# Cross-attention layer followed by a top-2 mixture-of-experts feed-forward layer

A Trainium2 kernel in raw Bass, and a series of changes to it. Each change is traced through the code, then its result is given.

The kernel runs eight batches of cross-attention with 16 heads, normalises the result, picks two of eight experts per token, and then runs 39 expert tiles of 128 rows each. Float32 operands are split into a high and a low float16 half, and `three` sums three of the four partial products in PSUM. Pool scatters routing entries into `table` and gathers token rows into four `xg` buffers. For each tile PE transposes and multiplies, ScalarE applies Silu and copies the high half of `xsT`, and VectorE computes the other halves and scales the result into one of two `yt` buffers. Every engine follows its own stream, and counted semaphores such as `z_full`, `silu_done`, `h_low`, `y_full`, `y_done` and `y_added` order the accesses to shared buffers.

## The inputs

The reference program's inputs, by name, type and shape:

~~~text
x: float32 [8, 256, 256]
ctx_1024: float32 [8, 120, 256]
g_xattn: float32 [1]
g_ffn: float32 [1]
L0_xattn_w_q: float32 [256, 1024]
L0_xattn_w_kv: float32 [256, 2048]
L0_xattn_w_out: float32 [1024, 256]
L0_xattn_b_out: float32 [256]
L0_ffn_W1: float32 [8, 1024, 256]
L0_ffn_W2: float32 [8, 256, 1024]
L0_ffn_Wr: float32 [8, 256]
~~~

## The kernel

This version passes the check below. Parts that the changes do not touch are left out, as marked.

~~~python
from contextlib import ExitStack
import numpy as np
import concourse.bass as bass
from concourse import mybir
ALU = mybir.AluOpType
ACT = mybir.ActivationFunctionType
AX = mybir.AxisListType
F32 = mybir.dt.float32
F16 = mybir.dt.float16
I32 = mybir.dt.int32
U32 = mybir.dt.uint32
RMAX = bass.bass_isa.ReduceOp.max
P = 128
B, N, D = 8, 256, 256
M = 120
HEADS, DH = 16, 64
INNER = HEADS * DH
E, DFF = 8, 1024
T = B * N
KC = D // P
NT = N // P
TT = T // P
PAIRS = HEADS // 2
GH = 4
GROUPS = NT * HEADS // GH
IC = INNER // P
FC = DFF // P
TOPK = 2
TILES = TOPK * T // P + E - 1
BLOCKS = T // P
XG = 4
EPS = 1e-5
W2_EARLY, W2_LATE = (0, 1, 2, 3), (4, 6, 7, 5)
POOL_LOW = {4: 3, 5: 3, 6: 3}
UP_W = 2.0 ** 14
UP_X = 2.0 ** 10
DOWN_Q = 2.0 ** -18
DOWN_KV = 2.0 ** -23
UP_H = 2.0 ** 6
LN_UP_P = float(np.log(4096.0))
EXPONENT = 0x7F800000
UP_W_OVER = float((2 * 127 + 14) << 23)
RSQRT_MAGIC = float(0x5F3759DF)
JOBS = [
# ... lines 45 to 54 left out
HIGH_STEPS = (0, 3, 3, 7)
SUM_STEPS = (3, 4, 5, 6)
ROUTE_STEPS = (4, 7)
PROLOGUE_JOBS = [(0, 0, n, "n") for n in ("XT", "Ka", "Kb", "Va", "Vb", "Q0", "Q1", "Q2", "Q3")]
EPILOGUE_JOBS = [(8, 0, "X2T0", "p"), (9, 0, "LG0", "p"), (9, 0, "OT1a", "p"), (9, 0, "OT1b", "p"), (10, 0, "RK0", "p"),
                 (10, 0, "PJ1", "p"), (11, 0, "X2T1", "p"), (12, 0, "LG1", "p"), (13, 0, "RK1", "p")]
JOB_BANKS = 3
HAS_HIGH = ("XT", "K", "V", "Q", "OT")
# ... lines 63 to 73 left out
    def of(self, step, *places):
        return [j for p in places or (0,) for j in self.steps.get((step, p), [])]
def batch_jobs(b, prev, nxt):
    jobs = [j for j in JOBS if (j[3] != "p" or prev) and (j[3] != "n" or nxt)]
    if not prev:
        return Jobs(jobs, len(PROLOGUE_JOBS), len(PROLOGUE_JOBS))
    high = sum(j[2].startswith(HAS_HIGH) for j in JOBS)
    first = len(PROLOGUE_JOBS) + sum(j[3] != "p" for j in JOBS)
    first_high = len(PROLOGUE_JOBS) + sum(j[3] != "p" and j[2].startswith(HAS_HIGH) for j in JOBS)
    return Jobs(jobs, (b - 1) * len(JOBS) + first, (b - 1) * high + first_high)
def epilogue_jobs():
    last = batch_jobs(B - 1, True, False)
    return Jobs(EPILOGUE_JOBS, last.k_end, last.h_end)
def run_batches(eng, body):
    body(0, 0, False, True)
    with eng.Fori(0, (B - 2) // 2) as i:
        body(i * 2 + 1, 1, True, True)
        body(i * 2 + 2, 0, True, True)
    body(B - 1, (B - 1) % 2, True, False)
def run_tiles(eng, step):
    step(0, 0, 1, 0, True, False)
    step(1, 1, 2, 0, False, False)
    with eng.Fori(0, (TILES - 3) // XG) as i:
        for j in range(XG):
            step(i * XG + 2 + j, j % 2, (3 + j) % XG, i + (3 + j) // XG, False, False)
    step(TILES - 1, (TILES - 1) % 2, None, None, False, True)
class Chain:
    def __init__(self, eng, sem):
        self.eng, self.sem, self.base, self.n = eng, sem, 0, 0
    def link(self, ins, constant=None):
        self.n += 1
        ins.then_inc(self.sem, 1)
        count = self.base + self.n
        if constant is not None and not isinstance(count, int):
            count = self.eng.to_reg(count)
            self.eng.wait_ge(constant, 1)
        self.eng.wait_ge(self.sem, count)
def build(nc, x, ctxT, wq, wkv, wo, bo, gx, gf, w1, w2, wr, out, xn2_dram, table):
    ctx = ExitStack()
    with ctx:
        def sem(name):
            return ctx.enter_context(nc.semaphore(name))
        def sb(name, shape, dt, scope=ctx):
            return scope.enter_context(nc.sbuf_tensor(name, shape, dt))
# ... lines 118 to 157 left out
        def heads(i):
            qT[i] = sb(f"qT{i}", [P, 2, PAIRS, N], F16, att)
            kT[i] = sb(f"kT{i}", [P, 2, PAIRS, 2 * M], F16, att)
            v[i] = sb(f"v{i}", [M, 2, HEADS, DH + 1], F16, att)
# ... lines 162 to 209 left out
        xg = [sb(f"xg{i}", [P, D], F32) for i in range(XG)]
        xsT = [sb(f"xsT{i}", [P, 2, KC, P], F16) for i in range(2)]
        hf = [sb(f"hf{i}", [P, DFF], F32) for i in range(2)]
        hT = [sb(f"hT{i}", [P, 2, FC, P], F16) for i in range(2)]
        yt = [sb(f"yt{i}", [P, D], F32) for i in range(2)]
        raw = w1s[:].rearrange("p e s k f -> p (e s k f)").bitcast(F32)
        raw_kv = raw[:, 0:4096].rearrange("p (k n) -> p k n", k=KC)
        raw_q = raw[:, 4096:6144].rearrange("p (k n) -> p k n", k=KC)
        raw_o = raw[:, 6144:8192].rearrange("p (k n) -> p k n", k=IC)
        raw_ctx = raw[:, 8192:8192 + KC * B * M].rearrange("p (k n) -> p k n", k=KC)
        x_all = [s[:].rearrange("p (t d) -> p t d", d=D) for s in stage]
        def pb(name):
            return ctx.enter_context(nc.psum_tensor(name, [P, 512], F32))
        s_bank = [pb(f"s_bank{i}") for i in range(2)]
        t_bank = pb("t_bank")
        o_bank = [pb(f"o_bank{i}") for i in range(2)]
        j_bank = [pb(f"j_bank{i}") for i in range(JOB_BANKS)]
        z_bank = o_bank
        const_done = sem("const_done")
        raw_in = [sem(f"raw_in{i}") for i in range(4)]
        small_in = sem("small_in")
        x_all_in = [sem(f"x_all_in{i}") for i in range(2)]
        xin_in = sem("xin_in")
        xres_in = [sem(f"xres_in{i}") for i in range(NT)]
        zero_done = sem("zero_done")
        amax_done = sem("amax_done")
        allmax_done = sem("allmax_done")
        scales_done = sem("scales_done")
        tanh_done = sem("tanh_done")
        router_scaled = sem("router_scaled")
        w_high = sem("w_high")
        w_low = sem("w_low")
        dve_chain = sem("dve_chain")
# ... lines 243 to 272 left out
        stage_low = sem("stage_low")
        w2_in = [sem(f"w2_in{e}") for e in range(E)]
        amc_summed = sem("amc_summed")
        amc_maxed = sem("amc_maxed")
        w2_low_pool = sem("w2_low_pool")
        blk_done = sem("blk_done")
        found_in = sem("found_in")
        found_T = sem("found_T")
        tables_done = sem("tables_done")
        rows_done = sem("rows_done")
        xg_in = [sem(f"xg_in{i}") for i in range(XG)]
        xs_full = sem("xs_full")
        xs_high = sem("xs_high")
        xs_low = sem("xs_low")
        z_full = sem("z_full")
        silu_done = sem("silu_done")
        h_high = sem("h_high")
        h_low = sem("h_low")
        y_full = sem("y_full")
        y_done = sem("y_done")
        y_added = sem("y_added")
        x2_out = [sem(f"x2_out{i}") for i in range(NT)]
        x_v = x.rearrange("(t p) d -> p t d", p=P)
        x_b = x.rearrange("(b t p) d -> b p t d", t=NT, p=P)
        out_t = out.rearrange("(t p) d -> t p d", p=P)
        x_t = x.rearrange("(t p) d -> t p d", p=P)
        xn2_t = xn2_dram.rearrange("(t p) d -> t p d", p=P)
        table_b = table.rearrange("(b r) c -> b (r c)", r=P)
        w1_v = w1.rearrange("e p k f -> e p (k f)")
        w2_v = w2.rearrange("e p c d -> e p (c d)")
        def w1_part(e, part, c):
            return w1s[:, bass.ds(e, 1), part].rearrange("p e k f -> p (e k f)")[:, c:c + 512]
        def w2_part(e, part, c):
            return w2s[:, e, part].rearrange("p c d -> p (c d)")[:, c:c + 512]
        w2_raw = [w2s[:, 4 + e].rearrange("p s c d -> p (s c d)").bitcast(F32) for e in range(4)]
        w2_raw += [t[:] for t in (*stage, *land)]
        SPLITS = ((raw_ctx, ctxs, 0), (raw_kv, wkvs, 1), (raw_q, wqs, 2), (raw_o, wos, 3))
        block = ctx.enter_context(nc.Block())
        @block.sync
        def _(sp):
# ... lines 313 to 320 left out
            for i in range(2):
                sp.dma_start(xn2_dram[T + 64 * i:T + 64 * i + 64, :], x2[1][64 * i:64 * i + 64, :]).then_inc(xn2_out[i], 16)
            sp.wait_ge(const_done, 9)
            sp.dma_start(table_b[0:P, :], pad[:].rearrange("p r c -> p (r c)")).then_inc(table_in, 16)
            sp.dma_start(table_b[P:P + 1, :], pad[0:1].rearrange("p r c -> p (r c)")).then_inc(table_in, 16)
            sp.wait_ge(xn_done, 1)
            sp.dma_start(stage[0][:], w1_v[0]).then_inc(stage_in[0], 16)
            def store(b, nt):
                sp.dma_start(out_t[bass.ds(b * 2 + nt, 1)].rearrange("a p d -> p (a d)"), x2[nt][:]).then_inc(x2_out[nt], 16)
            def store_norm(b, nt):
                sp.wait_ge(xn2_done, b * 2 + nt + 1)
                sp.dma_start(xn2_t[bass.ds(b * 2 + nt, 1)].rearrange("a p d -> p (a d)"), xn2[nt][:]).then_inc(xn2_out[nt], 16)
            def body(b, parity, prev, nxt):
                jobs = batch_jobs(b, prev, nxt)
                if prev:
                    sp.wait_ge(job_free, jobs.k0)
                    store(b - 1, 0)
                sp.dma_start(xres[0][:], x_t[bass.ds(b * 2, 1)].rearrange("a p d -> p (a d)")).then_inc(xres_in[0], 16)
                if prev:
                    store_norm(b - 1, 0)
                    sp.wait_ge(job_free, jobs.at["PJ1"][1] + 1)
                    store(b - 1, 1)
                if not nxt:
                    for e in range(4):
                        sp.dma_start(w2_raw[e], w2_v[e]).then_inc(w2_in[e], 16)
                sp.dma_start(xres[1][:], x_t[bass.ds(b * 2 + 1, 1)].rearrange("a p d -> p (a d)")).then_inc(xres_in[1], 16)
                if prev:
                    store_norm(b - 1, 1)
                    sp.wait_ge(stage_low, b * 4)
                if nxt:
                    sp.dma_start(stage[1 - parity][:], w1_v[bass.ds(b + 1, 1)].rearrange("a p n -> p (a n)")).then_inc(
                        stage_in[1 - parity], 16)
                else:
# ... lines 354 to 369 left out
        def _(pool):
            def load_x(b):
                if b:
                    pool.wait_ge(xn_done, b)
                pool.dma_start(xin[:], x_b[b]).then_inc(xin_in, 16)
            load_x(0)
            pool.memset(ident[:], 0.0).then_inc(pool_chain, 1)
            pool.memset(upper[:], 1.0).then_inc(pool_chain, 1)
            pool.memset(ones[:], 1.0).then_inc(const_done, 1)
            pool.iota(iota8[:], [[1, E]], base=0, channel_multiplier=0,
                      allow_small_or_imprecise_dtypes=True).then_inc(const_done, 1)
            pool.iota(token[:], [[P, TT]], base=0, channel_multiplier=1,
                      allow_small_or_imprecise_dtypes=True).then_inc(const_done, 1)
            pool.iota(seg[:], [[T, E]], base=0, channel_multiplier=0,
                      allow_small_or_imprecise_dtypes=True).then_inc(const_done, 1)
            pool.iota(row_id[:], [[0, 1]], base=0, channel_multiplier=1,
                      allow_small_or_imprecise_dtypes=True).then_inc(const_done, 1)
            pool.iota(tile_id[:], [[1, TILES + 1]], base=0, channel_multiplier=0,
                      allow_small_or_imprecise_dtypes=True).then_inc(const_done, 1)
            pool.memset(pad[:], 0.0).then_inc(pool_chain, 1)
            pool.wait_ge(pool_chain, 3)
            pool.iota(pad[:, :, 0], [[1, P]], base=T, channel_multiplier=0,
                      allow_small_or_imprecise_dtypes=True).then_inc(const_done, 1)
            pool.affine_select(out=ident[:], in_=ident[:], compare_op=ALU.not_equal, fill=1.0, base=0,
                               pattern=[[-1, P]], channel_multiplier=1).then_inc(const_done, 1)
            pool.affine_select(out=upper[:], in_=upper[:], compare_op=ALU.is_gt, fill=0.0, base=0,
                               pattern=[[1, P]], channel_multiplier=-1).then_inc(const_done, 1)
            pool.wait_ge(amax_done, 4)
            pool.partition_all_reduce(amax_all[:], amax[:], P, RMAX).then_inc(allmax_done, 1)
# ... lines 399 to 402 left out
            def residual(m):
                pool.wait_ge(xres_in[m % 2], 16 * (m // 2 + 1))
                if m == 0:
                    pool.wait_ge(tanh_done, 2)
                pool.tensor_tensor(xres[m % 2][:], xres[m % 2][:], bout[:], ALU.add).then_inc(xb_done, 1)
            def norm_scale(m):
                c, y, a, sc, sh = (ln_b[m % 2][:, k:k + 1] for k in (0, 1, 2, 3, 4))
                pool.wait_ge(ln2_start, m + 1)
                for _ in range(3):
                    chain.link(pool.tensor_scalar(a, y, y, c, ALU.mult, ALU.mult))
                    chain.link(pool.tensor_scalar(a, a, -0.5, 1.5, ALU.mult, ALU.add))
                    chain.link(pool.tensor_tensor(y, y, a, ALU.mult))
                chain.link(pool.tensor_scalar(sc, y, UP_X, None, ALU.mult))
                chain.link(pool.tensor_scalar(a, mv2[m % 2][:, 0:1], -1.0, None, ALU.mult))
                pool.tensor_tensor(sh, a, sc, ALU.mult).then_inc(ln2_done, 1)
            def scatter(m):
                pool.wait_ge(route_done, m + 1)
                if m == 0:
                    pool.wait_ge(table_in, 32)
                for k in range(TOPK):
                    if m or k:
                        pool.wait_ge(scattered, 16 * (m * TOPK + k))
                    if k == 0:
                        pool.sem_inc(slots_free, 1)
                    pool.indirect_dma_start(out=table[:], out_offset=bass.IndirectOffsetOnAxis(slot[m % 2][:, k:k + 1], 0),
                                            in_=entry[m % 2][:, k, :], in_offset=None).then_inc(scattered, 16)
            def reduce_stage(q):
                pool.wait_ge(amc_done, q + 1)
                pool.partition_all_reduce(amc_all[q % 2][:], amc[q % 2][:], P, RMAX).then_inc(amc_reduced, 1)
            def split_low(q, chunks):
                for k in chunks:
                    pool.wait_ge(stage_high, 4 * q + k + 1)
                    c = 512 * k
                    chunk = stage[q % 2][:, c:c + 512]
                    chain.link(pool.tensor_scalar(chunk, chunk, upw[q % 2][:], None, ALU.mult))
                    pool.tensor_tensor(w1_part(q, 1, c), chunk, w1_part(q, 0, c), ALU.subtract).then_inc(stage_low, 1)
            def reduce_w2(late):
                g = slice(4 * late, 4 * late + 4)
                if not late:
                    pool.wait_ge(amc_maxed, 1)
                pool.wait_ge(amc_summed, 1 + late)
                pool.partition_all_reduce(amc2_all[:, g].rearrange("p e k -> p (e k)"), amc2[:, g].rearrange("p e k -> p (e k)"),
                                          P, RMAX).then_inc(amc_reduced, 1)
# ... lines 446 to 469 left out
            pool.wait_ge(blk_done, 1)
            pool.wait_ge(scattered, 16 * TT * TOPK)
            pool.indirect_dma_start(out=found[0:TILES, :], out_offset=None, in_=table_b,
                                    in_offset=bass.IndirectOffsetOnAxis(blk[0:TILES, :], 0)).then_inc(found_in, 16)
            reduce_w2(True)
            def gather(t):
                if t >= XG:
                    pool.wait_ge(xs_full, t - XG + 1)
                pool.indirect_dma_start(out=xg[t % XG][:], out_offset=None, in_=xn2_dram[:],
                                        in_offset=bass.IndirectOffsetOnAxis(row_of[:, t:t + 1], 0)).then_inc(xg_in[t % XG], 16)
            pool.wait_ge(rows_done, 1)
            for i in range(NT):
# ... lines 482 to 502 left out
        def _(act):
# ... lines 504 to 507 left out
            act.wait_ge(small_in, 64)
            nc.scalar.activation(wrs[:], wrs[:], ACT.Copy, scale=1.0 / UP_X).then_inc(router_scaled, 1)
            nc.scalar.activation(tg[:], tg[:], ACT.Tanh).then_inc(tanh_done, 1)
            act.wait_ge(scales_done, 1)
            for src, dst, i in SPLITS:
                for k in range(src.shape[1]):
                    nc.scalar.activation(dst[:, 0, k, :], src[:, k, :], ACT.Copy,
                                         scale=up[:, i:i + 1]).then_inc(w_high, 1)
            def job(j, par):
                name, k, bank, h = j
# ... lines 518 to 521 left out
                if name == "XT":
                    nc.scalar.activation(xnT[:, 0].rearrange("p k n -> p (k n)"), src[:], ACT.Copy).then_inc(job_high, 1)
                elif name[0] == "K":
                    c = 4 * (name == "Kb")
# ... lines 526 to 530 left out
                elif name[0] == "V":
                    c = 8 * (name == "Vb")
                    nc.scalar.activation(v[par][:, 0, c:c + 8, 0:DH], src[0:M, :].rearrange("p (h d) -> p h d", d=DH),
                                         ACT.Copy, scale=DOWN_KV).then_inc(job_high, 1)
                elif name[0] == "Q":
                    c = 2 * int(name[1])
                    nc.scalar.activation(qT[par][:, 0, c:c + 2, :], src[:].rearrange("p (c n) -> p c n", c=2),
                                         ACT.Copy, scale=DOWN_Q).then_inc(job_high, 1)
                else:
                    c = 4 * (name[3] == "b")
                    nc.scalar.activation(oT[:, 0, c:c + 4, :], src[:].rearrange("p (c n) -> p c n", c=4),
                                         ACT.Copy).then_inc(job_high, 1)
            def pT_split(g, s):
                act.wait_ge(pT_full, g + 1)
                nc.scalar.activation(pT[s % 2][:, 0], t_bank[0:M, :].rearrange("p (h n) -> p h n", h=GH),
                                     ACT.Copy).then_inc(pT_high, 1)
            def exps(g, s, prev):
                act.wait_ge(bias_done, g + 1)
                if prev or s >= 2:
                    act.wait_ge(pT_full, g - 1)
                for h in range(GH):
                    ins = nc.scalar.activation(pr[s % 2][:, h, :], s_bank[s % 2][:, h * M:(h + 1) * M], ACT.Exp,
                                               bias=ebias[s % 2][:, h:h + 1], scale=logit_scale[:])
                ins.then_inc(exp_done, 1)
            for j in Jobs(PROLOGUE_JOBS, 0, 0).of(0):
                job(j, 0)
            def gate_ratio(b, nt):
                act.wait_ge(mask_done, b * 2 + nt + 1)
                nc.scalar.activation(ratio[nt][:, 0:1], top[nt][:, 0:1], ACT.Exp, bias=top[nt][:, 1:2],
                                     scale=-1.0).then_inc(ratio_done, 1)
            def norm_x(b):
                count = (b + 1) * 16 if isinstance(b, int) else act.to_reg((b + 1) * 16)
                act.wait_ge(xn_done, 1)
                act.wait_ge(xin_in, count)
                for t in range(NT):
                    ins = nc.scalar.activation(xn[:, t, :], xin[:, t, :], ACT.Identity, scale=ln_scale[:, bass.ds(b * 2 + t, 1)],
                                               bias=ln_shift[:, bass.ds(b * 2 + t, 1)])
                ins.then_inc(xn_done, 1)
            def norm2(b, nt):
                act.wait_ge(ln2_done, b * 2 + nt + 1)
                act.wait_ge(xn2_out[nt], b * 16 + 16)
                nc.scalar.activation(xn2[nt][:], x2[nt][:], ACT.Identity, scale=ln_b[nt][:, 3:4],
                                     bias=ln_b[nt][:, 4:5]).then_inc(xn2_done, 1)
            def stage_sum(q, par, k):
                if k == 0:
                    act.wait_ge(stage_in[par], q // 2 * 16 + 16 if isinstance(q, int) else (q - par) * 8 + 16)
                c = 512 * k
                ins = nc.scalar.activation(w1_part(q, 0, c), stage[par][:, c:c + 512], ACT.Abs, accum_out=amc[par][:, k:k + 1])
                if k == 3:
                    ins.then_inc(amc_done, 1)
            def split_high(q, par, k):
                if k == 0:
                    count = q + 1 if isinstance(q, int) else act.to_reg(q + 1)
                    act.wait_ge(xn_done, 1)
                    act.wait_ge(upw_done, count)
                c = 512 * k
                nc.scalar.activation(w1_part(q, 0, c), stage[par][:, c:c + 512], ACT.Copy,
                                     scale=upw[par][:]).then_inc(stage_high, 1)
            def w2_sums(experts, chunks, done, junk):
                for n, e in enumerate(experts):
                    act.wait_ge(w2_in[e], 16)
                    for k in chunks:
                        ins = nc.scalar.activation(junk(len(chunks) * n + k - chunks[0]), w2_raw[e][:, 512 * k:512 * k + 512], ACT.Abs,
                                                   accum_out=amc2[:, e, k:k + 1])
                if done:
                    ins.then_inc(amc_summed, 1)
            def w2_high(e):
                act.wait_ge(upw_done, E + 1 + e // 4)
                if e >= 4:
                    act.wait_ge(stage_low, (E + e - 3) * 4)
                for k in range(4):
                    c = 512 * k
                    nc.scalar.activation(w2_part(e, 0, c), w2_raw[e][:, c:c + 512], ACT.Copy,
                                         scale=upw2[:, e:e + 1]).then_inc(stage_high, 1)
            def body(b, parity, prev, nxt):
                jobs = batch_jobs(b, prev, nxt)
# ... lines 607 to 630 left out
            for s in range(8, 14):
# ... lines 632 to 642 left out
                if s in (11, 12):
                    w2_high(W2_EARLY[s - 11])
            spare = [t[:].rearrange("p a c n -> p (a c n)") for t in hT] + [t[:].bitcast(F16) for t in hf]
            spare = [t[:, 512 * k:512 * k + 512] for t in spare for k in range(4)]
            for e in W2_EARLY[2:]:
                w2_high(e)
            w2_sums(W2_LATE[1:], range(4), True, lambda n: spare[n])
            w2_high(4)
            def x_high(t, par, first):
                act.wait_ge(xs_full, t + 1)
                if not first:
                    act.wait_ge(z_full, t * 2 - 2)
                nc.scalar.activation(xsT[par][:, 0].rearrange("p k n -> p (k n)"), s_bank[par][:, 0:D],
                                     ACT.Copy).then_inc(xs_high, 1)
            def later(sem, t, a):
                count = t * 2 + a + 1 if isinstance(t, int) else act.to_reg(t * 2 + a + 1)
                act.wait_ge(tables_done, 1)
                act.wait_ge(sem, count)
            def silu(t, par, early):
                for a in range(2):
                    if not early:
                        act.wait_ge(h_low, t * 2 + a - 3)
                    later(z_full, t, a)
                    nc.scalar.activation(hf[par][:, 512 * a:512 * a + 512], z_bank[a][:], ACT.Silu,
                                         scale=z_scale[:, bass.ds(t, 1)]).then_inc(silu_done, 1)
            act.wait_ge(tables_done, 1)
            x_high(0, 0, True)
            def step(t, par, buf, before, first, last):
                if not last:
                    x_high(t + 1, 1 - par, first)
                if first:
                    w2_high(5)
                    w2_high(6)
                silu(t, par, isinstance(t, int) and t < 2)
                if first:
                    w2_high(7)
            run_tiles(act, step)
        @block.vector
        def _(dve):
            chain = Chain(dve, dve_chain)
            for i in range(2):
                for h in range(2):
                    nc.vector.memset(kT[i][64:128, h, :, 0:M], 0.0)
                    nc.vector.memset(kT[i][0:64, h, :, M:2 * M], 0.0)
                    nc.vector.memset(v[i][:, h, :, DH:DH + 1], 1.0 - h).then_inc(zero_done, 1)
            nc.vector.memset(x2[1][:], 0.0).then_inc(spare_zero, 1)
            for i in range(2):
                nc.vector.memset(amc[i][:, 4:5], 1e-30)
            nc.vector.memset(amc2[:, :, 4:5], 1e-30)
            dve.wait_ge(const_done, 9)
            chain.link(nc.vector.tensor_copy(base[0][:], seg[:]))
            for t in range(TT):
# ... lines 695 to 738 left out
            for src, dst, i in SPLITS:
                for k in range(src.shape[1]):
                    n += 1
                    dve.wait_ge(w_high, n)
                    nc.vector.scalar_tensor_tensor(out=dst[:, 1, k, :], in0=src[:, k, :], scalar=up[:, i:i + 1],
                                                   in1=dst[:, 0, k, :], op0=ALU.mult,
                                                   op1=ALU.subtract).then_inc(w_low, 1)
            def low(dst, src, high, scale, inc):
                if scale == 1.0:
                    ins = nc.vector.tensor_tensor(dst, src, high, ALU.subtract)
                else:
                    ins = nc.vector.scalar_tensor_tensor(out=dst, in0=src, scalar=scale, in1=high,
                                                         op0=ALU.mult, op1=ALU.subtract)
                if inc is not None:
                    ins.then_inc(inc, 1)
            def job(j, par, b, prev_b, first=False):
# ... lines 755 to 791 left out
                elif name[:3] == "X2T":
                    nc.vector.tensor_copy(xn2T[int(name[3])][:].rearrange("p k n -> p (k n)"), src[:, 0:D]).then_inc(job_free, 1)
                elif name[:2] == "LG":
                    nt = int(name[2])
                    count = k + 1 if isinstance(k, int) else dve.to_reg(k + 1)
                    dve.wait_ge(const_done, 1)
                    dve.wait_ge(job_full, count)
                    choose(nt, src[:, 0:E])
                    choose_masks(nt, k)
# ... lines 801 to 804 left out
            def norm2_start(nt):
                c, y = (ln_b[nt][:, k:k + 1] for k in range(2))
                chain.link(nc.vector.bn_stats(stats2[nt][:], x2[nt][:]), const_done)
                chain.link(nc.vector.bn_aggr(mv2[nt][:], stats2[nt][:]))
                chain.link(nc.vector.tensor_scalar(c, mv2[nt][:, 1:2], EPS, None, ALU.add))
                nc.vector.tensor_scalar(y.bitcast(I32), c.bitcast(I32), -0.5, RSQRT_MAGIC, ALU.mult,
                                        ALU.add).then_inc(ln2_start, 1)
            def choose(nt, logits):
                chain.link(nc.vector.max(top[nt][:], logits), const_done)
                nc.vector.max_index(top_at[nt][:], top[nt][:], logits).then_inc(job_free, 1)
            def choose_masks(nt, k):
                dve.wait_ge(job_free, k + 1)
                chain.link(nc.vector.tensor_tensor(chosen[nt][:], iota8[:].unsqueeze(1).to_broadcast([P, TOPK, E]),
                                                   top_at[nt][:, 0:TOPK].unsqueeze(2).to_broadcast([P, TOPK, E]),
                                                   ALU.is_equal))
                nc.vector.tensor_tensor(mask[nt][:], chosen[nt][:, 0, :], chosen[nt][:, 1, :], ALU.add).then_inc(mask_done, 1)
# ... lines 821 to 833 left out
            def stage_scale(n, power, bounds, up):
                dve.wait_ge(amc_reduced, n)
                chain.link(nc.vector.tensor_reduce(power, bounds, AX.X, ALU.max))
                chain.link(nc.vector.tensor_scalar(power.bitcast(U32), power.bitcast(U32), EXPONENT, None, ALU.bitwise_and),
                           const_done)
                nc.vector.tensor_scalar(up.bitcast(I32), power.bitcast(I32), -1.0, UP_W_OVER, ALU.mult,
                                        ALU.add).then_inc(upw_done, 1)
# ... lines 841 to 848 left out
            def w2_scale(late):
                g = slice(4 * late, 4 * late + 4)
                stage_scale(E + 1 + late, pw2[:, g], amc2_all[:, g], upw2[:, g])
            def w1_low(k):
                c = 512 * k
                dve.wait_ge(stage_high, 4 * (E - 1) + k + 1)
                nc.vector.scalar_tensor_tensor(out=w1_part(E - 1, 1, c), in0=stage[1][:, c:c + 512], scalar=upw[1][:],
                                               in1=w1_part(E - 1, 0, c), op0=ALU.mult, op1=ALU.subtract).then_inc(stage_low, 1)
            def split_low(e, chunks=range(4)):
                for k in chunks:
                    dve.wait_ge(stage_high, 4 * (E + e) + k + 1)
                    c = 512 * k
                    nc.vector.scalar_tensor_tensor(out=w2_part(e, 1, c), in0=w2_raw[e][:, c:c + 512], scalar=upw2[:, e:e + 1],
                                                   in1=w2_part(e, 0, c), op0=ALU.mult, op1=ALU.subtract).then_inc(stage_low, 1)
# ... lines 863 to 870 left out
            def pT_split(g, s):
                dve.wait_ge(pT_high, g + 1)
                low(pT[s % 2][:, 1], t_bank[0:M, :].rearrange("p (h n) -> p h n", h=GH), pT[s % 2][:, 0], 1.0, pT_low)
            def norm_o(g, s):
                bank = o_bank[s % 2][:, 0:GH * (DH + 1)].rearrange("p (h d) -> p h d", h=GH)
                dve.wait_ge(av_full, g + 1)
                chain.link(nc.vector.reciprocal(rsum[s % 2][:], bank[:, :, DH]))
                c = (s % 4) * GH * DH
                nc.vector.tensor_tensor(o[s % 8 // 4][:, c:c + GH * DH].rearrange("p (h d) -> p h d", h=GH), bank[:, :, 0:DH],
                                        rsum[s % 2][:].unsqueeze(2).to_broadcast([P, GH, DH]), ALU.mult).then_inc(norm_done, 1)
            for j in Jobs(PROLOGUE_JOBS, 0, 0).of(0):
                job(j, 0, 0, 0)
            LINKS = 36
# ... lines 884 to 961 left out
            dve.wait_ge(found_T, 1)
            nc.vector.tensor_copy(row_of[:], j_bank[0][:, 0:TILES]).then_inc(rows_done, 1)
            chain.link(nc.vector.tensor_copy(gate_y[:], j_bank[0][:, 64:64 + TILES]))
            chain.link(nc.vector.reciprocal(h8, pw1[:]))
            chain.link(nc.vector.tensor_scalar(h8, h8, UP_H, None, ALU.mult))
            chain.link(nc.vector.tensor_scalar(count, pw1[:], 1.0 / (UP_W * UP_X), None, ALU.mult))
            def by_tile(vec, dst):
                chain.link(nc.vector.tensor_tensor(by_expert[:], one_hot[:], vec.unsqueeze(1).to_broadcast([P, TILES, E]),
                                                   ALU.mult))
                chain.link(nc.vector.tensor_reduce(dst[:], by_expert[:], AX.X, ALU.add))
            by_tile(count, z_scale)
            by_tile(h8, h_scale)
            nc.vector.tensor_copy(tmp[:, 0:1], z_scale[:, 0:1]).then_inc(tables_done, 1)
            w2_scale(True)
            split_low(4, range(POOL_LOW.get(4, 4)))
            def y_scales():
                chain.link(nc.vector.scalar_tensor_tensor(out=y8, in0=pw1[:], scalar=2.0 ** -20, in1=pw2[:], op0=ALU.mult,
                                                          op1=ALU.mult))
                chain.link(nc.vector.tensor_scalar(y8, y8, tg[:, 1:2], None, ALU.mult))
                by_tile(y8, y_scale)
                chain.link(nc.vector.tensor_tensor(gate_y[:], gate_y[:], y_scale[:], ALU.mult))
            def x_low(t, par):
                dve.wait_ge(xs_high, t + 1)
                nc.vector.tensor_tensor(xsT[par][:, 1].rearrange("p k n -> p (k n)"), s_bank[par][:, 0:D],
                                        xsT[par][:, 0].rearrange("p k n -> p (k n)"), ALU.subtract).then_inc(xs_low, 1)
            def h_split(t, par):
                for a in range(2):
                    count = t * 2 + a + 1 if isinstance(t, int) else dve.to_reg(t * 2 + a + 1)
                    h = hf[par][:, 512 * a:512 * a + 512].rearrange("p (c n) -> p c n", c=4)
                    dve.wait_ge(const_done, 1)
                    dve.wait_ge(silu_done, count)
                    nc.vector.tensor_scalar(hT[par][:, 0, 4 * a:4 * a + 4, :], h, h_scale[:, bass.ds(t, 1)], None,
                                            ALU.mult).then_inc(h_high, 1)
                    dve.wait_ge(h_high, t * 2 + a + 1)
                    nc.vector.scalar_tensor_tensor(out=hT[par][:, 1, 4 * a:4 * a + 4, :], in0=h,
                                                   scalar=h_scale[:, bass.ds(t, 1)], in1=hT[par][:, 0, 4 * a:4 * a + 4, :],
                                                   op0=ALU.mult, op1=ALU.subtract).then_inc(h_low, 1)
            def y_gated(t, par, first):
                dve.wait_ge(y_full, t + 1)
                if not first:
                    dve.wait_ge(y_added, t * 16 - 16)
                nc.vector.tensor_scalar(yt[par][:], j_bank[par][:, 0:D], gate_y[:, bass.ds(t, 1)], None,
                                        ALU.mult).then_inc(y_done, 1)
            x_low(0, 0)
            def step(t, par, buf, before, first, last):
                if first:
                    split_low(5, range(POOL_LOW.get(5, 4)))
                if not last:
                    x_low(t + 1, 1 - par)
                if first:
                    y_scales()
                    split_low(6, range(POOL_LOW.get(6, 4)))
                h_split(t, par)
                if first:
                    split_low(7, range(POOL_LOW.get(7, 4)))
                else:
                    y_gated(t - 1, 1 - par, isinstance(t, int) and t < 3)
            run_tiles(dve, step)
            y_gated(TILES - 1, (TILES - 1) % 2, False)
        @block.tensor
        def _(pe):
            pe.wait_ge(const_done, 9)
            def three(out, lhs, rhs):
                n = len(lhs)
                for i in range(n):
                    for a, c in ((0, 0), (0, 1), (1, 0)):
                        ins = pe.matmul(out, lhs[i](a), rhs[i](c), start=(i == 0 and a + c == 0),
                                        stop=(i == n - 1 and a == 1))
                return ins
            def job(j, par, b, jobs):
                name, k, bank, h = j
                dst = j_bank[bank]
                if not (isinstance(k, int) and k < JOB_BANKS):
                    pe.wait_ge(job_free, k - JOB_BANKS + 1)
                if name == "XT":
# ... lines 1037 to 1095 left out
            def transposes(g, s, first):
                pe.wait_ge(exp_done, g + 1)
                if not first:
                    pe.wait_ge(pT_low, g)
                for h in range(GH):
                    ins = pe.transpose(t_bank[0:M, h * P:(h + 1) * P], pr[s % 2][:, h, :], ident[:])
                ins.then_inc(pT_full, 1)
            def values(g, s, par, first):
                pe.wait_ge(pT_low, g + 1)
                if not first:
                    pe.wait_ge(norm_done, g - 1)
                for h in range(GH):
                    head = (s % 4) * GH + h
                    ins = three(o_bank[s % 2][:, h * (DH + 1):(h + 1) * (DH + 1)],
                                [lambda a: pT[s % 2][:, a, h, :]], [lambda a: v[par][:, a, head, :]])
                ins.then_inc(av_full, 1)
# ... lines 1112 to 1118 left out
            KIND = {name: kind for _, _, name, kind in JOBS}
# ... lines 1120 to 1122 left out
                def run(js):
                    for j in js:
                        kind = KIND[j[0]]
                        job(j, 1 - parity, b + 1 if kind == "n" else b - 1 if kind == "p" else b, jobs)
# ... lines 1127 to 1151 left out
            pe.wait_ge(job_free, jobs.k_end)
            f = found[0:TILES, :].rearrange("t (r c) -> t r c", c=2)
            pe.transpose(j_bank[0][:, 0:TILES], f[:, :, 0], ident[0:TILES, 0:TILES])
            pe.transpose(j_bank[0][:, 64:64 + TILES], f[:, :, 1], ident[0:TILES, 0:TILES]).then_inc(found_T, 1)
            def tile_T(t, par, buf, before, first):
                pe.wait_ge(xg_in[buf], before * 16 + 16)
                if not first:
                    pe.wait_ge(xs_low, t - 1)
                for kc in range(KC):
                    ins = pe.transpose(s_bank[par][:, kc * P:(kc + 1) * P], xg[buf][:, kc * P:(kc + 1) * P], ident[:])
                ins.then_inc(xs_full, 1)
            def expert(t):
                return pe.value_load(expert_of[0:1, bass.ds(t, 1)], min_val=0, max_val=E - 1)
            def up_product(e, t, par, first):
                pe.wait_ge(xs_low, t + 1)
                for a in range(2):
                    if not first:
                        pe.wait_ge(silu_done, t * 2 + a - 1)
                    for q in range(4):
                        c = (4 * a + q) * P
                        ins = three(z_bank[a][:, q * P:(q + 1) * P],
                                    [lambda p, kc=kc: w1s[:, bass.ds(e, 1), p, kc, c:c + P].rearrange("p e f -> p (e f)")
                                     for kc in range(KC)],
                                    [lambda p, kc=kc: xsT[par][:, p, kc, :] for kc in range(KC)])
                    ins.then_inc(z_full, 1)
            def down_product(e, t, par, first):
                pe.wait_ge(h_low, t * 2 + 2)
                if not first:
                    pe.wait_ge(y_done, t - 1)
                ins = three(j_bank[par][:, 0:D], [lambda a, fc=fc: hT[par][:, a, fc, :] for fc in range(FC)],
                            [lambda a, fc=fc: w2s[:, bass.ds(e, 1), a, fc, :].rearrange("p e d -> p (e d)") for fc in range(FC)])
                ins.then_inc(y_full, 1)
            pe.wait_ge(tables_done, 1)
            pe.wait_ge(stage_low, 4 * E)
            tile_T(0, 0, 0, 0, True)
            last_expert = [None]
            def step(t, par, buf, before, first, last):
                reload = last or (not isinstance(t, int) and buf == (2 + 1) % XG)
                e_before = expert(t - 1) if reload else last_expert[0]
                e = last_expert[0] = expert(t)
                if not last:
                    tile_T(t + 1, 1 - par, buf, before, first)
                up_product(e, t, par, first)
                if isinstance(t, int) and t == 1:
                    pe.wait_ge(stage_low, 8 * E - sum(4 - k for k in POOL_LOW.values()))
                    pe.wait_ge(w2_low_pool, sum(4 - k for k in POOL_LOW.values()))
                if not first:
                    down_product(e_before, t - 1, 1 - par, isinstance(t, int) and t < 3)
            run_tiles(pe, step)
            down_product(last_expert[0], TILES - 1, (TILES - 1) % 2, False)
INPUTS = ("x", "ctxT", "wq", "wkv", "wo", "bo", "gx", "gf", "w1", "w2", "wr")
def kernel(x, ctx_1024, g_xattn, g_ffn, L0_xattn_w_q, L0_xattn_w_kv, L0_xattn_w_out, L0_xattn_b_out, L0_ffn_W1, L0_ffn_W2,
           L0_ffn_Wr):
    import concourse.bacc as bacc
    from concourse.bass_utils import run_bass_kernel_spmd
    def rows(a, k):
        return np.asarray(a).reshape(k, P, -1).transpose(1, 0, 2)
    layout = {
        "x": np.asarray(x).reshape(T, D),
        "ctxT": np.asarray(ctx_1024).reshape(B * M, KC, P).transpose(2, 1, 0),
        "wq": rows(L0_xattn_w_q, KC),
        "wkv": rows(L0_xattn_w_kv, KC),
        "wo": rows(L0_xattn_w_out, IC),
        "bo": np.asarray(L0_xattn_b_out),
# ... lines 1216 to 1223 left out
    args = [nc.dram_tensor(f"in_{name}", arrays[f"in_{name}"].shape, F32, kind="ExternalInput").ap() for name in INPUTS]
    out = nc.dram_tensor("out", (T + P, D), F32, kind="ExternalOutput").ap()
    xn2_dram = nc.dram_tensor("xn2", (T + P, D), F32, kind="Internal").ap()
    table = nc.dram_tensor("table", (P * (P + 1), 2), F32, kind="Internal").ap()
# ... lines 1228 to 1231 left out
~~~

## The check

Each version is built for the chip and then run in the instruction-level simulator with its race detector on. The run must end, and the outputs must be finite and agree with the reference within bounds. A version can fail by a data race (a PSUM bank conflict among them), a semaphore race, a deadlock, NaN or inf, wrong values, a read of memory that it has not written, or a refusal by the build. The simulator fills memory that was never written with NaN and refuses most reads of bytes that still belong to an earlier tile.

## Change 1, to the kernel above

~~~diff
--- before.py
+++ after.py
@@ -420,8 +420,8 @@
                 if m == 0:
                     pool.wait_ge(table_in, 32)
                 for k in range(TOPK):
-                    if m or k:
-                        pool.wait_ge(scattered, 16 * (m * TOPK + k))
+                    if m and k == 0:
+                        pool.wait_ge(scattered, 16 * m * TOPK)
                     if k == 0:
                         pool.sem_inc(slots_free, 1)
                     pool.indirect_dma_start(out=table[:], out_offset=bass.IndirectOffsetOnAxis(slot[m % 2][:, k:k + 1], 0),
~~~

The second scatter of each `m` is now issued without waiting for the first, and one wait on `scattered` per `m` covers both scatters of the previous `m`. Two things are to be checked: whether the two scatters of one `m` write different rows of `table`, and whether each remaining wait on `scattered` names a count reached only once every scatter issued before it has landed.

`scatter` issues two indirect DMAs per `m`, one per column `slot[m % 2][:, k:k + 1]`, and each is a plain copy of `entry[m % 2][:, k, :]` into `table`. A row named by both columns would keep one entry in either order, and the other pick would be lost, so the routing needs distinct rows with the wait too. The layout has room for them: `seg` spaces the experts T = 2048 rows apart, and `table` has 128 * 129 = 16512 rows, 16384 for eight experts plus 128. The dropped wait ordered only writes to different bytes.

Each scatter adds 16. Ahead of the pair of `m`, exactly 2m scatters have been issued, so `scattered` reaches 16 * m * TOPK = 32m only when all of them have landed. The page "DMA: Bandwidth & Descriptors" of the Trainium skill warns that DMAs sharing a semaphore mix their partial counts, but no wait shown names a count inside a pair. `pool.sem_inc(slots_free, 1)` still follows the wait. The read of `table_b` waits for 16 * 16 * 2 = 512, all 32 scatters.

Verdict: it passes the check.

Result: the version passed the check.

## Change 2, on top of change 1

~~~diff
--- before.py
+++ after.py
@@ -224,7 +224,7 @@
         t_bank = pb("t_bank")
         o_bank = [pb(f"o_bank{i}") for i in range(2)]
         j_bank = [pb(f"j_bank{i}") for i in range(JOB_BANKS)]
-        z_bank = o_bank
+        z_bank, hT_bank = o_bank, [t_bank, j_bank[2]]
         const_done = sem("const_done")
         raw_in = [sem(f"raw_in{i}") for i in range(4)]
         small_in = sem("small_in")
@@ -285,6 +285,7 @@
         xs_high = sem("xs_high")
         xs_low = sem("xs_low")
         z_full = sem("z_full")
+        hT_full = sem("hT_full")
         silu_done = sem("silu_done")
         h_high = sem("h_high")
         h_low = sem("h_low")
@@ -658,13 +659,16 @@
                 count = t * 2 + a + 1 if isinstance(t, int) else act.to_reg(t * 2 + a + 1)
                 act.wait_ge(tables_done, 1)
                 act.wait_ge(sem, count)
-            def silu(t, par, early):
+            def silu(t, par):
                 for a in range(2):
-                    if not early:
-                        act.wait_ge(h_low, t * 2 + a - 3)
                     later(z_full, t, a)
                     nc.scalar.activation(hf[par][:, 512 * a:512 * a + 512], z_bank[a][:], ACT.Silu,
                                          scale=z_scale[:, bass.ds(t, 1)]).then_inc(silu_done, 1)
+            def h_split(t, par):
+                for a in range(2):
+                    later(hT_full, t, a)
+                    nc.scalar.activation(hT[par][:, 0, 4 * a:4 * a + 4, :], hT_bank[a][:].rearrange("p (c n) -> p c n", c=4),
+                                         ACT.Copy, scale=h_scale[:, bass.ds(t, 1)]).then_inc(h_high, 1)
             act.wait_ge(tables_done, 1)
             x_high(0, 0, True)
             def step(t, par, buf, before, first, last):
@@ -673,7 +677,8 @@
                 if first:
                     w2_high(5)
                     w2_high(6)
-                silu(t, par, isinstance(t, int) and t < 2)
+                silu(t, par)
+                h_split(t, par)
                 if first:
                     w2_high(7)
             run_tiles(act, step)
@@ -986,14 +991,9 @@
                                         xsT[par][:, 0].rearrange("p k n -> p (k n)"), ALU.subtract).then_inc(xs_low, 1)
             def h_split(t, par):
                 for a in range(2):
-                    count = t * 2 + a + 1 if isinstance(t, int) else dve.to_reg(t * 2 + a + 1)
-                    h = hf[par][:, 512 * a:512 * a + 512].rearrange("p (c n) -> p c n", c=4)
-                    dve.wait_ge(const_done, 1)
-                    dve.wait_ge(silu_done, count)
-                    nc.vector.tensor_scalar(hT[par][:, 0, 4 * a:4 * a + 4, :], h, h_scale[:, bass.ds(t, 1)], None,
-                                            ALU.mult).then_inc(h_high, 1)
                     dve.wait_ge(h_high, t * 2 + a + 1)
-                    nc.vector.scalar_tensor_tensor(out=hT[par][:, 1, 4 * a:4 * a + 4, :], in0=h,
+                    nc.vector.scalar_tensor_tensor(out=hT[par][:, 1, 4 * a:4 * a + 4, :],
+                                                   in0=hT_bank[a][:].rearrange("p (c n) -> p c n", c=4),
                                                    scalar=h_scale[:, bass.ds(t, 1)], in1=hT[par][:, 0, 4 * a:4 * a + 4, :],
                                                    op0=ALU.mult, op1=ALU.subtract).then_inc(h_low, 1)
             def y_gated(t, par, first):
@@ -1011,6 +1011,8 @@
                 if first:
                     y_scales()
                     split_low(6, range(POOL_LOW.get(6, 4)))
+                else:
+                    y_gated(t - 1, 1 - par, isinstance(t, int) and t < 3)
                 h_split(t, par)
                 if first:
                     split_low(7, range(POOL_LOW.get(7, 4)))
@@ -1164,16 +1166,21 @@
                 return pe.value_load(expert_of[0:1, bass.ds(t, 1)], min_val=0, max_val=E - 1)
             def up_product(e, t, par, first):
                 pe.wait_ge(xs_low, t + 1)
+                if not first:
+                    pe.wait_ge(silu_done, t * 2)
                 for a in range(2):
-                    if not first:
-                        pe.wait_ge(silu_done, t * 2 + a - 1)
-                    for q in range(4):
-                        c = (4 * a + q) * P
-                        ins = three(z_bank[a][:, q * P:(q + 1) * P],
-                                    [lambda p, kc=kc: w1s[:, bass.ds(e, 1), p, kc, c:c + P].rearrange("p e f -> p (e f)")
-                                     for kc in range(KC)],
-                                    [lambda p, kc=kc: xsT[par][:, p, kc, :] for kc in range(KC)])
-                    ins.then_inc(z_full, 1)
+                    three(z_bank[a][:], [lambda p, kc=kc: xsT[par][:, p, kc, :] for kc in range(KC)],
+                          [lambda p, kc=kc: w1s[:, bass.ds(e, 1), p, kc, 512 * a:512 * a + 512].rearrange("p e f -> p (e f)")
+                           for kc in range(KC)]).then_inc(z_full, 1)
+            def hidden_T(t, par, first):
+                if not first:
+                    pe.wait_ge(h_low, t * 2)
+                for a in range(2):
+                    pe.wait_ge(silu_done, t * 2 + a + 1)
+                    for c in range(4):
+                        ins = pe.transpose(hT_bank[a][:, c * P:(c + 1) * P], hf[par][:, (4 * a + c) * P:(4 * a + c + 1) * P],
+                                           ident[:])
+                    ins.then_inc(hT_full, 1)
             def down_product(e, t, par, first):
                 pe.wait_ge(h_low, t * 2 + 2)
                 if not first:
@@ -1197,6 +1204,7 @@
                     pe.wait_ge(w2_low_pool, sum(4 - k for k in POOL_LOW.values()))
                 if not first:
                     down_product(e_before, t - 1, 1 - par, isinstance(t, int) and t < 3)
+                hidden_T(t, par, first)
             run_tiles(pe, step)
             down_product(last_expert[0], TILES - 1, (TILES - 1) % 2, False)
 INPUTS = ("x", "ctxT", "wq", "wkv", "wo", "bo", "gx", "gf", "w1", "w2", "wr")
~~~

The up product now puts tokens on partitions, PE transposes `hf` into `hT_bank`, ScalarE writes the high half of `hT`, and a `y_gated` call is added before `h_split`. Two things are to be checked: whether silu's writes of `hf[par]` stay behind the `hidden_T` reads two tiles earlier, and whether `y_done` rises exactly once per tile, as its waiters count.

Silu of tile t writes `hf[par]`, last read by the eight transposes of tile t - 2. The fourth transpose of each half raises `hT_full`, to 2t - 3 and 2t - 2. The page "TensorE: Matmul & The Clock Gate" of the Trainium skill states that matmuls complete in program order, so each increment covers the three transposes before it. ScalarE's `h_split` for tile t - 2 waited for both counts earlier in the same stream. This place holds.

VectorE's step now has two `else` branches calling `y_gated(t - 1, 1 - par, isinstance(t, int) and t < 3)`. In step 1 both calls are for tile 0 with `first` true. The first waits for `y_full` at 1, writes `yt[0]` and raises `y_done` to 1, which hands the buffer to its reader. The second finds `y_full` already at 1, skips the wait on `y_added`, and writes `yt[0]` again. Nothing orders this write after the read, which is a data race.

Its increment takes `y_done` to 2 for one tile, a second fault that announces `yt[1]` too early. It follows the racing write.

Verdict: it fails with a data race.

Result: the version failed with a data race.

~~~text
RaceCondition: Single-core race (core 0)
WRITE(yt0) without proper synchronization with prior op READ(yt0) that updates y_added to 16, but this WRITE only waited on y_added >= 0. The prior op is SDMA packets on SWDGE queue 0 (qPoolDynamic) engines 0,1,2,3,4,5,6,7,8,9,10,11,12,13,14,15 (#45 on engine 0).
Prior Instruction I-970 :  PL DMACopy out=[dt.float32@out_set:[[256, 2176], [1, 256]]] in=[dt.float32@yt0_set:[[256, 128], [1, 256]], dt.int32@row_of_set:[[39, 128], [1, 1]], R[Pool_last_index_968]] queue=qPoolDynamic mode=Copy oob_is_err=True cce_op=AluOpType.add single_packet=False ant_dge_precooked=False  update:S[y_added]+=16
[cut]
~~~

## Change 3, to the kernel above

~~~diff
--- before.py
+++ after.py
@@ -224,7 +224,7 @@
         t_bank = pb("t_bank")
         o_bank = [pb(f"o_bank{i}") for i in range(2)]
         j_bank = [pb(f"j_bank{i}") for i in range(JOB_BANKS)]
-        z_bank = o_bank
+        z_bank, hT_bank = o_bank, [t_bank, j_bank[2]]
         const_done = sem("const_done")
         raw_in = [sem(f"raw_in{i}") for i in range(4)]
         small_in = sem("small_in")
@@ -285,6 +285,7 @@
         xs_high = sem("xs_high")
         xs_low = sem("xs_low")
         z_full = sem("z_full")
+        hT_full = sem("hT_full")
         silu_done = sem("silu_done")
         h_high = sem("h_high")
         h_low = sem("h_low")
@@ -658,13 +659,16 @@
                 count = t * 2 + a + 1 if isinstance(t, int) else act.to_reg(t * 2 + a + 1)
                 act.wait_ge(tables_done, 1)
                 act.wait_ge(sem, count)
-            def silu(t, par, early):
+            def silu(t, par):
                 for a in range(2):
-                    if not early:
-                        act.wait_ge(h_low, t * 2 + a - 3)
                     later(z_full, t, a)
                     nc.scalar.activation(hf[par][:, 512 * a:512 * a + 512], z_bank[a][:], ACT.Silu,
                                          scale=z_scale[:, bass.ds(t, 1)]).then_inc(silu_done, 1)
+            def h_split(t, par):
+                for a in range(2):
+                    later(hT_full, t, a)
+                    nc.scalar.activation(hT[par][:, 0, 4 * a:4 * a + 4, :], hT_bank[a][:].rearrange("p (c n) -> p c n", c=4),
+                                         ACT.Copy, scale=h_scale[:, bass.ds(t, 1)]).then_inc(h_high, 1)
             act.wait_ge(tables_done, 1)
             x_high(0, 0, True)
             def step(t, par, buf, before, first, last):
@@ -673,7 +677,8 @@
                 if first:
                     w2_high(5)
                     w2_high(6)
-                silu(t, par, isinstance(t, int) and t < 2)
+                silu(t, par)
+                h_split(t, par)
                 if first:
                     w2_high(7)
             run_tiles(act, step)
@@ -986,14 +991,9 @@
                                         xsT[par][:, 0].rearrange("p k n -> p (k n)"), ALU.subtract).then_inc(xs_low, 1)
             def h_split(t, par):
                 for a in range(2):
-                    count = t * 2 + a + 1 if isinstance(t, int) else dve.to_reg(t * 2 + a + 1)
-                    h = hf[par][:, 512 * a:512 * a + 512].rearrange("p (c n) -> p c n", c=4)
-                    dve.wait_ge(const_done, 1)
-                    dve.wait_ge(silu_done, count)
-                    nc.vector.tensor_scalar(hT[par][:, 0, 4 * a:4 * a + 4, :], h, h_scale[:, bass.ds(t, 1)], None,
-                                            ALU.mult).then_inc(h_high, 1)
                     dve.wait_ge(h_high, t * 2 + a + 1)
-                    nc.vector.scalar_tensor_tensor(out=hT[par][:, 1, 4 * a:4 * a + 4, :], in0=h,
+                    nc.vector.scalar_tensor_tensor(out=hT[par][:, 1, 4 * a:4 * a + 4, :],
+                                                   in0=hT_bank[a][:].rearrange("p (c n) -> p c n", c=4),
                                                    scalar=h_scale[:, bass.ds(t, 1)], in1=hT[par][:, 0, 4 * a:4 * a + 4, :],
                                                    op0=ALU.mult, op1=ALU.subtract).then_inc(h_low, 1)
             def y_gated(t, par, first):
@@ -1011,11 +1011,11 @@
                 if first:
                     y_scales()
                     split_low(6, range(POOL_LOW.get(6, 4)))
+                else:
+                    y_gated(t - 1, 1 - par, isinstance(t, int) and t < 3)
                 h_split(t, par)
                 if first:
                     split_low(7, range(POOL_LOW.get(7, 4)))
-                else:
-                    y_gated(t - 1, 1 - par, isinstance(t, int) and t < 3)
             run_tiles(dve, step)
             y_gated(TILES - 1, (TILES - 1) % 2, False)
         @block.tensor
@@ -1164,16 +1164,21 @@
                 return pe.value_load(expert_of[0:1, bass.ds(t, 1)], min_val=0, max_val=E - 1)
             def up_product(e, t, par, first):
                 pe.wait_ge(xs_low, t + 1)
+                if not first:
+                    pe.wait_ge(silu_done, t * 2)
                 for a in range(2):
-                    if not first:
-                        pe.wait_ge(silu_done, t * 2 + a - 1)
-                    for q in range(4):
-                        c = (4 * a + q) * P
-                        ins = three(z_bank[a][:, q * P:(q + 1) * P],
-                                    [lambda p, kc=kc: w1s[:, bass.ds(e, 1), p, kc, c:c + P].rearrange("p e f -> p (e f)")
-                                     for kc in range(KC)],
-                                    [lambda p, kc=kc: xsT[par][:, p, kc, :] for kc in range(KC)])
-                    ins.then_inc(z_full, 1)
+                    three(z_bank[a][:], [lambda p, kc=kc: xsT[par][:, p, kc, :] for kc in range(KC)],
+                          [lambda p, kc=kc: w1s[:, bass.ds(e, 1), p, kc, 512 * a:512 * a + 512].rearrange("p e f -> p (e f)")
+                           for kc in range(KC)]).then_inc(z_full, 1)
+            def hidden_T(t, par, first):
+                if not first:
+                    pe.wait_ge(h_low, t * 2)
+                for a in range(2):
+                    pe.wait_ge(silu_done, t * 2 + a + 1)
+                    for c in range(4):
+                        ins = pe.transpose(hT_bank[a][:, c * P:(c + 1) * P], hf[par][:, (4 * a + c) * P:(4 * a + c + 1) * P],
+                                           ident[:])
+                    ins.then_inc(hT_full, 1)
             def down_product(e, t, par, first):
                 pe.wait_ge(h_low, t * 2 + 2)
                 if not first:
@@ -1197,6 +1202,7 @@
                     pe.wait_ge(w2_low_pool, sum(4 - k for k in POOL_LOW.values()))
                 if not first:
                     down_product(e_before, t - 1, 1 - par, isinstance(t, int) and t < 3)
+                hidden_T(t, par, first)
             run_tiles(pe, step)
             down_product(last_expert[0], TILES - 1, (TILES - 1) % 2, False)
 INPUTS = ("x", "ctxT", "wq", "wkv", "wo", "bo", "gx", "gf", "w1", "w2", "wr")
~~~

The up product now puts tokens on partitions, PE transposes `hf` into `hT_bank`, ScalarE writes the high half of `hT`, and `y_gated` moves ahead of `h_split`. Two things are to be checked: whether `t_bank` and `j_bank[2]` are free of other accesses whenever `hidden_T` writes them, and whether silu, without its `h_low` wait, overwrites `hf[par]` only after its earlier transposes.

In attention ScalarE reads `t_bank` and raises `pT_high`; VectorE waits for that, reads the bank and raises `pT_low`; `values` on PE waits for `pT_low` at g + 1. PE has thus waited past both readers. For the job banks it runs `pe.wait_ge(job_free, jobs.k_end)` before the tiles. There `tile_T` uses `s_bank`, `up_product` uses `o_bank`, and `down_product` uses `j_bank[0]` and `j_bank[1]`. Between tiles `hidden_T` waits for `h_low` at 2t: both low halves of tile t - 1 are done, and each had waited for ScalarE's `h_high`.

VectorE no longer reads `hf`, so the transposes are its only readers. ScalarE's `h_split` of tile t - 1 waits for `hT_full` at 2t before silu of tile t starts, and the transposes of tile t - 2 ended at 2t - 2.

The moved `y_gated` needs `y_full` at t from `down_product` of tile t - 1, whose `h_low` count 2t was raised in step t - 1. That product precedes `hidden_T` in PE's step, so no circle forms.

Verdict: it passes the check.

Result: the version passed the check.

## Change 4, on top of change 3

~~~diff
--- before.py
+++ after.py
@@ -421,8 +421,8 @@
                 if m == 0:
                     pool.wait_ge(table_in, 32)
                 for k in range(TOPK):
-                    if m or k:
-                        pool.wait_ge(scattered, 16 * (m * TOPK + k))
+                    if m and k == 0:
+                        pool.wait_ge(scattered, 16 * m * TOPK)
                     if k == 0:
                         pool.sem_inc(slots_free, 1)
                     pool.indirect_dma_start(out=table[:], out_offset=bass.IndirectOffsetOnAxis(slot[m % 2][:, k:k + 1], 0),
~~~

In `scatter`, the wait between the two indirect DMAs of one `m` is dropped, leaving a single wait on `scattered` at the start of each later `m`. Two things are to be checked: whether the `table` rows named by the two columns of `slot[m % 2]` never coincide, and whether `slots_free` is raised only after all scatters reading the released `slot` and `entry` buffers have finished.

The two DMAs of one `m` take row numbers from columns 0 and 1 of `slot[m % 2]` and copy without accumulating. If two entries shared a row, one would overwrite the other, and the dropped wait would only have fixed which survived; the lost entry could not be found through `table_b` again. Distinct rows are therefore a condition of the routing itself, in the version it starts from as well. `base[0]` starts from `seg`, which gives each expert T = 2048 rows, one for every token. Writes to different rows need no order between them. The pad stores are ordered ahead by `pool.wait_ge(table_in, 32)`.

At `k == 0` the order is the wait for 32m, then `pool.sem_inc(slots_free, 1)`, then both DMAs. Only 2m scatters of 16 each are issued by then, so 32m cannot be made up of partial completions. When `slots_free` becomes m + 2, no DMA still reads the buffers of m - 1. The pair of `m` itself is covered by the wait for 32(m + 1) ahead of the next increment, and the last pair by the wait for 512.

Verdict: it passes the check.

Result: the version passed the check.

## Change 5, on top of change 4

~~~diff
--- before.py
+++ after.py
@@ -991,9 +991,14 @@
                                         xsT[par][:, 0].rearrange("p k n -> p (k n)"), ALU.subtract).then_inc(xs_low, 1)
             def h_split(t, par):
                 for a in range(2):
+                    count = t * 2 + a + 1 if isinstance(t, int) else dve.to_reg(t * 2 + a + 1)
+                    h = hf[par][:, 512 * a:512 * a + 512].rearrange("p (c n) -> p c n", c=4)
+                    dve.wait_ge(const_done, 1)
+                    dve.wait_ge(silu_done, count)
+                    nc.vector.tensor_scalar(hT[par][:, 0, 4 * a:4 * a + 4, :], h, h_scale[:, bass.ds(t, 1)], None,
+                                            ALU.mult).then_inc(h_high, 1)
                     dve.wait_ge(h_high, t * 2 + a + 1)
-                    nc.vector.scalar_tensor_tensor(out=hT[par][:, 1, 4 * a:4 * a + 4, :],
-                                                   in0=hT_bank[a][:].rearrange("p (c n) -> p c n", c=4),
+                    nc.vector.scalar_tensor_tensor(out=hT[par][:, 1, 4 * a:4 * a + 4, :], in0=h,
                                                    scalar=h_scale[:, bass.ds(t, 1)], in1=hT[par][:, 0, 4 * a:4 * a + 4, :],
                                                    op0=ALU.mult, op1=ALU.subtract).then_inc(h_low, 1)
             def y_gated(t, par, first):
~~~

VectorE's `h_split` again computes both halves of `hT` from `hf`, while ScalarE's `h_split` still writes the high half from `hT_bank`. Two things are to be checked: whether each write of `hT[par][:, 0]` is ordered against every other access to it, and whether `hf` holds the hidden values with the axis on partitions that `down_product` needs.

Two engines now write `hT[par][:, 0]`. VectorE's `h_split` waits for `const_done` and `silu_done`, writes the chunk, raises `h_high`, waits for `h_high`, and reads the chunk as `in1` of the low half. ScalarE's `h_split` waits for `tables_done` and `hT_full`, writes the same chunk and raises `h_high` too.

Take tile 0 with a = 0. Silu brings `silu_done` to 1. VectorE writes the chunk, its own increment takes `h_high` to 1, so its wait passes without ScalarE, and it reads `hT[0][:, 0]`. On the other path `hidden_T` skips its `h_low` wait because `first` is true, transposes, and raises `hT_full` to 1; ScalarE then writes `hT[0][:, 0]`. Neither of these two VectorE instructions raises a count that this path waits for, so ScalarE's write is unordered against VectorE's read. That is a data race.

The axis is a second fault: `up_product` leaves tokens on the partitions of `hf`, while `down_product` contracts over the partitions of `hT` and needs hidden units there. The wrong values would be found when the outputs are compared, after the race in tile 0.

Verdict: it fails with a data race.

Result: the version failed with a data race.

~~~text
RaceCondition: Single-core race (core 0)
WRITE(hT0) without proper synchronization with prior op READ(hT0) which is DVE instruction #930, but this WRITE is only synchronized with DVE instructions through #916.
Prior Instruction I-3750 : DVE TensorScalarPtr wait:S[h_high]>=1 out=[dt.float16@hT0_set+1024:[[2048, 128], [1, 512]]] in=[dt.float32@hf0_set:[[1024, 128], [1, 512]], dt.float32@h_scale_set:[[39, 128], [1, 1]], dt.float16@hT0_set:[[2048, 128], [1, 512]]] op0=AluOpType.mult reverse0=False op1=AluOpType.subtract reverse1=False apply_transpose=False is_tensor_scalar_addr=False is_scalar_tensor_tensor=True is_tensor_tensor_scan=False negate_second_output=False  update:S[h_low]++1
[cut]
~~~
